# A change to a kernel

A Trainium2 kernel in raw Bass. Each change is traced through the code before it is run; then its result is given, and at the end why.

## The inputs

From the reference program:

~~~python
kernel_name = 'mk_decoder_postln_d1_seqx_r4_4de6a4'
~~~

The reference program's inputs, by name, type and shape:

~~~text
x: float32 [4, 512, 512]
itok_BxS_13_99985: int32 [4, 512]
ctx_2048: float32 [4, 512, 512]
L0_attn_Wq: float32 [512, 512]
L0_attn_Wk: float32 [512, 512]
L0_attn_Wv: float32 [512, 512]
L0_attn_Wo: float32 [512, 512]
L0_attn_Wg1: float32 [512, 32]
L0_attn_Wg2: float32 [32, 512]
L0_attn_norm_weight: float32 [512]
L0_ffn_gate_weight: float32 [128, 512]
L0_ffn_gate_up_proj: float32 [48, 384, 512]
L0_ffn_down_proj: float32 [48, 512, 192]
L0_ffn_old_to_new: int32 [128]
~~~

## The kernel

This version passes the check below. Parts that the changes do not touch are left out, as marked.

~~~python
from contextlib import ExitStack
import numpy as np
import concourse.bass as bass
from concourse import mybir
F32 = mybir.dt.float32
F32R = mybir.dt.float32r
BF16 = mybir.dt.bfloat16
F16 = mybir.dt.float16
I32 = mybir.dt.int32
U32 = mybir.dt.uint32
ALU = mybir.AluOpType
ACT = mybir.ActivationFunctionType
AX = mybir.AxisListType
P = 128
D = 512
KC = D // P
NB, SEQ = 4, 512
CH = SEQ // P
TOK = NB * SEQ
NT = TOK // P
H, HD = 16, 32
G = D // P
HG = P // HD
RANK = 32
# ... lines 25 to 34 left out
CAP = 192
HALF = CAP // 2
NA, NBB = 12, 16
GE = 8
NG = E2 // GE
ROW = D + E2
LAST = 8
LT = NT // LAST
SPARE = 2 * P
# ... lines 44 to 49 left out
SORT_PACK = [("before", P, (P,)), ("ids", P, (NT,)), ("tile_no", P, (SLOT_T,)), ("n_iota", P, (E2,)),
             ("ab_iota", P, (NA + NBB,)), ("place_no", GE * NA, (NBB,)), ("diag8", GE * NA, (GE,))]
# ... lines 52 to 54 left out
    for name, rows, shape in parts:
# ... lines 56 to 59 left out
def shape_constants():
# ... lines 61 to 70 left out
    cos, sin = np.cos(ang).astype(f), np.sin(ang).astype(f)
# ... lines 72 to 90 left out
def build(nc, d):
    with ExitStack() as ctx:
        def sb(name, shape, dt=F32):
            return ctx.enter_context(nc.sbuf_tensor(name, shape, dt))
        def sem(name):
            return ctx.enter_context(nc.semaphore(name))
        def sem2(name):
            return [sem(name + "_even"), sem(name + "_odd")]
        def unpack(name, parts):
# ... lines 100 to 102 left out
            for _, rows, shape in parts:
                n = int(np.prod(shape))
                part = pack[0:rows, at:at + n]
                if len(shape) == 2:
                    part = part.rearrange("p (a b) -> p a b", b=shape[1])
# ... lines 108 to 111 left out
        def whole(t):
            return t[(slice(None),) * len(t.shape)]
        arena = sb("arena", [P, ARENA])
        cut = [0]
        def take(name, shape, dt=F32):
# ... lines 117 to 119 left out
            part = arena[0:shape[0], at:at + words]
            if dt != F32:
                part = part.bitcast(dt)
            axes = "abcd"[:len(shape) - 1]
            if len(axes) == 1:
                return part
            return part.rearrange(f"p ({' '.join(axes)}) -> p {' '.join(axes)}", **dict(zip(axes[1:], shape[2:])))
# ... lines 127 to 132 stand in the diff
        before, ids, tile_no, n_iota, ab_iota, place_no, diag8 = unpack("sort_pack", SORT_PACK)
        raw = sb("raw", [P, 4, KC, D])
        w_hi = sb("w_hi", [P, 4, KC, D], F32R)
        w_lo = sb("w_lo", [P, 4, KC, D], F32R)
        x_hi = sb("x_hi", [P, KC, P], F32R); x_lo = sb("x_lo", [P, KC, P], F32R)
        o_hi = sb("o_hi", [P, KC, P], F32R); o_lo = sb("o_lo", [P, KC, P], F32R)
        gatew = sb("gatew", [OLD, D])
        o2n_i = sb("o2n_i", [OLD, 1], I32)
        ones = sb("ones", [P, P])
        zero = sb("zero", [P, D])
# ... lines 143 to 147 left out
        q_act = take("q_act", [P, D]); k_act = take("k_act", [P, D])
        rot1_q = take("rot1_q", [P, D]); rot1_k = take("rot1_k", [P, D])
        rot2_q = take("rot2_q", [P, D]); rot2_k = take("rot2_k", [P, D])
        q_rot = take("q_rot", [P, D]); k_rot = take("k_rot", [P, D])
# ... lines 152 to 164 left out
        gated = take("gated", [P, G, P])
        squares = take("squares", [P, G, P])
        ms_eps = take("ms_eps", [P, H]); rms_inv = take("rms_inv", [P, H])
        normed = take("normed", [P, G, P])
        r_wide = take("r_wide", [P, D])
# ... lines 170 to 245 left out
        place_token = take("place_token", [HALF, E2 + GE, 2], I32)
        xg = whole(w_lo).bitcast(F32).rearrange("p e k n -> p (e k n)")[0:HALF, 0:4 * 2 * ROW].rearrange("p (a h n) -> p a h n", a=4, h=2)
# ... lines 248 to 250 left out
        h_a = take("h_a", [P, 2, CAP])
        h_c = take("h_c", [P, 2, CAP])
# ... lines 253 to 258 stand in the diff
        PT, PX, PO, PM, PS = 0, 1, 2, 3, 4
        attn_in = sem("attn_in"); late_in = sem("late_in"); sort_in = sem("sort_in"); gate_in = sem("gate_in"); ctx_in = sem("ctx_in"); wv_in = sem2("wv_in"); wq_in = sem2("wq_in"); wk_in = sem2("wk_in"); wo_in = sem("wo_in")
        w_high = sem("w_high"); w_split = sem("w_split"); x_high = sem("x_high"); x_split = sem("x_split")
        o_high = sem("o_high")
        xT_in = sem2("xT_in")
        x_in = sem2("x_in")
        setup = sem("setup"); zeroed = sem("zeroed"); sort_v = sem("sort_v"); sort_p = sem("sort_p")
        slot_sorted = sem("slot_sorted"); slots_cleared = sem("slots_cleared"); slots_named = sem("slots_named"); name_set = sem("name_set")
        rows_cleared = sem("rows_cleared")
# ... lines 268 to 274 stand in the diff
        g1_made = sem("g1_made"); g1_copied = sem("g1_copied"); gate_made = sem("gate_made"); gate_sig = sem("gate_sig")
        scored = sem("scored"); masked = sem("masked")
        add_made = sem("add_made"); add_cut = sem("add_cut"); st_decayed = sem("st_decayed"); st_new = sem("st_new")
        o_made = sem("o_made"); o_gated = sem("o_gated"); squared = sem("squared"); ms_made = sem("ms_made")
        ms_plus = sem("ms_plus"); rms_made = sem("rms_made"); o_normed = sem("o_normed")
        r_spread = sem("r_spread"); r_turned = sem("r_turned"); wg2_high = sem("wg2_high"); wg2_split = sem("wg2_split"); g1_low = sem("g1_low"); oT_copied = sem("oT_copied"); wo_made = sem("wo_made")
        r1_made = sem("r1_made"); stat_made = sem("stat_made"); mv_made = sem("mv_made")
        ve_made = sem("ve_made"); rstd_made = sem("rstd_made"); x1_made = sem("x1_made"); x1_kept = sem2("x1_kept")
        slot_token_in = sem("slot_token_in"); x1_got = sem2("x1_got")
# ... lines 284 to 288 left out
        router_v = sem("router_v"); rstep = sem("weights_v"); w_inverted = sem("w_inverted"); es_made = sem("es_made"); routed = sem("routed"); x2_kept = sem2("x2_kept")
# ... lines 290 to 293 left out
        tab_masked = sem("tab_masked"); tab_step = sem("tab_step"); passed = sem("passed")
# ... lines 295 to 302 stand in the diff
                step(0, c, c == 0, False)
            with eng.Fori(0, NB - 1) as i:
                for c in range(2, CH):
# ... lines 306 to 314 left out
        def last_of(b, c):
            return (b, c - 1) if c else (b - 1, CH - 1)
        def at_least(eng, s, n):
            if not (isinstance(n, int) and n <= 0):
                eng.wait_ge(s, n)
# ... lines 320 to 353 left out
        def _(sp):
# ... lines 355 to 376 left out
            def spare_rows():
                for k in range(2):
                    r = TOK + k * P
                    sp.dma_start(x1_d[r:r + P, :], zero[:, :]).then_inc(x1_kept[k], 16)
# ... lines 381 to 386 stand in the diff
                sp.dma_start(x1_d[bass.ds(P * t, P), :], x1o[:, c % 2, :]).then_inc(x1_kept[c % 2], 16)
            def a_tile(b, c, first, last):
                t = 4 * b + c
                if not first and not last:
# ... lines 391 to 396 stand in the diff
                    sp.dma_start(whole(raw), d["ctxw"]).then_inc(ctx_in, 16)
                if not (isinstance(t, int) and t < 2):
                    store_x1(*last_of(*last_of(b, c)))
                    sp.dma_start(x_res[:, c % 2, :], d["x"][bass.ds(P * t, P), :]).then_inc(x_in[c % 2], 16)
# ... lines 401 to 405 left out
            def load_up(n, p, k):
                at_least(sp, gu_made[p], k)
                sp.dma_start(wgu[p], d["gu"][bass.ds(n, 1)].rearrange("a p k o -> (a p) k o"), max_dma_last_dim=2048).then_inc(gu_in[p], 16)
            def load_down(n, p, k):
                at_least(sp, dn_split[p], k)
                sp.dma_start(wdn[p][:, 0, :], d["dn"][bass.ds(n, 1), 0:P, :].rearrange("a p h -> (a p) h")).then_inc(dn_in[p], 16)
                sp.dma_start(wdn[p][P // 2:P, 1, :], d["dn"][bass.ds(n, 1), P:FI, :].rearrange("a p h -> (a p) h")).then_inc(dn_in[p], 16)
# ... lines 413 to 424 left out
            sp.dma_start(whole(wnat), x2_d[0:TOK, D:ROW].rearrange("(j p) n -> p j n", p=P)).then_inc(wnat_in, 16)
            def keep_places(g):
                rows = token_of_place_d[bass.ds(g * GE * CAP, GE * CAP), :]
                sp.wait_ge(tab_cut, g + 1)
                sp.dma_start(rows.rearrange("(r b) a -> r (b a)", b=NBB), tab_i[:, :]).then_inc(places_kept, 16)
            def read_places(g):
                rows = token_of_place_d[bass.ds(g * GE * CAP, GE * CAP), :]
# ... lines 432 to 441 left out
            experts(sp, load_expert, between)
# ... lines 443 to 452 stand in the diff
                sp.dma_start(d["out"][LT * q * P:LT * (q + 1) * P, :].rearrange("(j p) n -> p j n", p=P), y_all[:, js, :])\
                  .then_inc(out_kept, 16)
            sp.wait_ge(out_kept, 16 * LAST)
        @block.tensor
        def _(pe):
# ... lines 458 to 466 left out
            def project(n, made, read, times, b, c):
# ... lines 468 to 470 left out
                three_passes(ps[:, PX, :], x_hi, x_lo, w_hi[:, n], w_lo[:, n]).then_inc(made, 1)
# ... lines 472 to 485 left out
            def sum_squares(b, c):
                t = 4 * b + c
                pe.wait_ge(squared, t + 1)
                pe.wait_ge(masked, 4 * (t + 1))
# ... lines 490 to 501 stand in the diff
                pe.wait_ge(oT_copied, t + 1)
# ... lines 503 to 506 left out
                three_passes(ps[:, PM, :], o_hi, o_lo, w_hi[:, 3], w_lo[:, 3], between=between).then_inc(wo_made, 1)
            def pick_router():
                pe.wait_ge(pick_v, 2)
                pe.wait_ge(masked, G)
                for k in range(KC):
                    pe.matmul(ps[:, PS + 1, k * E2:(k + 1) * E2], gatew[:, k * P:(k + 1) * P], pick[:, :], start=True, stop=True)
                pe.matmul(ps[:, PS + 1, KC * E2:(KC + 1) * E2], ones[:, :], pick[:, :], start=True, stop=True).then_inc(sort_p, 1)
            def a_tile(b, c, first, last):
# ... lines 515 to 521 stand in the diff
                m.then_inc(q_turned, 1)
                if not last:
                    project_v(bn, cn)
                if not first:
                    sum_squares(*last_of(b, c))
                if isinstance(t, int) and t == 1:
# ... lines 528 to 531 left out
                pe.wait_ge(k_rotated, t + 1)
                pe.wait_ge(qT_copied, t + 1)
                pe.wait_ge(qT_decayed, t + 1)
                for g in range(G):
                    m = pe.transpose(ps[:, PT, g * P:(g + 1) * P], k_rot[:, g * P:(g + 1) * P], eye[:, :])
                m.then_inc(k_turned, 1)
                pe.wait_ge(g1_low, t + 1)
                if first:
                    pe.wait_ge(wg2_split, 1)
# ... lines 541 to 558 stand in the diff
                    pe.wait_ge(gate_sig, t + 1)
                    for g in range(G):
                        m = pe.matmul(ps[:, PM, g * P:(g + 1) * P], k_dec[:, c % 2, g * P:(g + 1) * P],
# ... lines 562 to 567 stand in the diff
                    pe.wait_ge(st_new, 3 * b + c)
                def from_state(i):
# ... lines 570 to 575 left out
                else:
                    project_o(*last_of(b, c), t, 3 * b + min(c + 1, 3), from_state)
                pe.wait_ge(v_copied, t + 1)
                pe.wait_ge(masked, 4 * t + G)
                for g in range(G):
                    for j in range(HG):
                        h = g * HG + j
# ... lines 583 to 603 stand in the diff
            pe.matmul(ps[:, PO, 0:E1 * NT], before, flat, start=True, stop=True)
            pe.matmul(ps[:, PO, 64:64 + E1 * NT], ones[:, :], flat, start=True, stop=True).then_inc(sort_p, 1)
# ... lines 606 to 612 stand in the diff
                return pe.value_load(eid_i[0:1, bass.ds(j, 1)], min_val=0, max_val=E1 - 1)
            def expert_part(w, e):
                return w[:, bass.ds(e, 1), :, :].rearrange("p a k n -> p (a k) n")
# ... lines 616 to 712 left out
            def c_down(p, k):
                pe.wait_ge(dn_split[p], k + 1)
                pe.wait_ge(h_split, 2 * k + p + 1)
# ... lines 716 to 723 left out
                m.then_inc(dn_made[p], 1)
            def c_expert(n, p, k, left, place, lap):
                first, last = is_first(n), left == 0
# ... lines 727 to 735 left out
        def _(act):
            def copy_v(b, c):
                t = 4 * b + c
                act.wait_ge(v_made, t + 1)
# ... lines 740 to 751 stand in the diff
                act.wait_ge(q_turned, t + 1)
                act.activation(whole(qT), ps[:, PT, :].rearrange("p (g t) -> p g t", g=G), ACT.Copy).then_inc(qT_copied, 1)
                if not last:
# ... lines 755 to 769 stand in the diff
                    act.activation(whole(o_hi), whole(normed), ACT.Copy).then_inc(o_high, 1)
                if not last:
                    silus(bn, cn, 1)
                if first:
# ... lines 774 to 776 left out
                if last:
                    act.wait_ge(ctx_in, 16)
                    act.wait_ge(k_made, NT)
# ... lines 780 to 783 left out
                act.activation(whole(squares), whole(gated), ACT.Square).then_inc(squared, 1)
            def spread_r(b, c):
                t = 4 * b + c
                act.wait_ge(rms_made, t + 1)
                at_least(act, r_turned, t)
                act.activation(r_wide[:, :].rearrange("p (h i) -> p h i", h=H), rms_inv[:, :].unsqueeze(2).to_broadcast([P, H, HD]),
                               ACT.Copy).then_inc(r_spread, 1)
# ... lines 791 to 804 left out
            act.activation(warm[:, :], minus_half[:, :], ACT.Silu)
            high_x(0, 0)
            for n, arrived in ((2, wv_in), (0, wq_in), (1, wk_in)):
                for i, half in enumerate(HALVES):
# ... lines 809 to 816 stand in the diff
            tiles_of_a(act, a_tile)
            spread_r(NB - 1, CH - 1)
            act.wait_ge(o_normed, NT)
            act.wait_ge(wo_made, NT - 1)
            act.activation(whole(o_hi), whole(normed), ACT.Copy).then_inc(o_high, 1)
# ... lines 822 to 828 left out
            def front(p, k):
                at_least(act, h1_made, 2 * (2 * k + p))
                for half in range(2):
                    cols = slice(half * HALF_D, (half + 1) * HALF_D)
                    act.wait_ge(s_made, 2 * (2 * k + p) + half + 1)
                    act.activation(s_act[:, cols], ps[:, BS + half, 0:HALF_D], ACT.Silu).then_inc(s_silu, 1)
# ... lines 835 to 868 left out
            def c_expert(n, p, k, left, place, lap):
                first, last = is_first(n), left == 0
# ... lines 871 to 898 left out
        def _(dve):
# ... lines 900 to 912 left out
            def place_tokens():
# ... lines 914 to 924 left out
                dve.tensor_tensor(whole(rank), whole(rank), whole(cum), ALU.add).then_inc(sort_v, 1)
                dve.wait_ge(sort_v, 8)
                dve.tensor_reduce(tiles[:, :], whole(lot), AX.X, ALU.add).then_inc(sort_v, 1)
                dve.tensor_tensor(whole(rank), whole(rank), whole(total), ALU.subtract).then_inc(sort_v, 1)
                dve.wait_ge(sort_v, 10)
                dve.tensor_tensor_scan(tiles_cum[:, :], ones[:, 0:E1], tiles[:, :], 0.0, ALU.mult, ALU.add).then_inc(sort_v, 1)
# ... lines 931 to 934 left out
                dve.tensor_scalar(start[:, :], start[:, :], float(P), None, ALU.mult).then_inc(sort_v, 1)
# ... lines 936 to 945 left out
                dve.tensor_reduce(dest[:, :], whole(rank).rearrange("p e j -> p j e"), AX.X, ALU.add).then_inc(sort_v, 1)
# ... lines 947 to 952 left out
                dve.scalar_tensor_tensor(dest_i[:, :], row_i[:, :], float(SLOT_T), slot_i[:, :], ALU.mult, ALU.add).then_inc(sort_v, 1)
# ... lines 954 to 959 left out
            def keep_router():
# ... lines 961 to 973 stand in the diff
                    s = sin[:, c, a * HD // 2:(a + 1) * HD // 2].unsqueeze(1).to_broadcast([P, H, HD // 2])
                    m = dve.tensor_tensor(rv[:, :, a, :], xv[:, :, 1 - a, :], s, ALU.mult)
# ... lines 976 to 985 stand in the diff
                    at_least(dve, k_decayed, 3 * b + c)
                dve.tensor_tensor(out[:, :], r1_[:, :], r2_[:, :], ALU.add).then_inc(done, 1)
            def plus_eps(b, c):
# ... lines 989 to 991 left out
                dve.tensor_scalar(ms_eps[:, :], ps[:, PS, 0:H], 1.0 / HD, 4 * RMS_EPS, ALU.mult, ALU.add).then_inc(ms_plus, 1)
            def low_g1(b, c):
                t = 4 * b + c
                dve.wait_ge(g1_copied, t + 1)
                part = slice(2 * RANK, 3 * RANK)
                dve.tensor_tensor(g1_parts[part, :], ps[part, PM, 0:P], g1_parts[part, :].bitcast(F32), ALU.subtract).then_inc(g1_low, 1)
            def norm_o(b, c):
                t = 4 * b + c
                dve.wait_ge(r_turned, t + 1)
                at_least(dve, oT_copied, t)
                dve.tensor_tensor(whole(normed), ps[:, PT, :].rearrange("p (g t) -> p g t", g=G), whole(gated), ALU.mult).then_inc(o_normed, 1)
            def low_o(b, c):
                t = 4 * b + c
                dve.wait_ge(o_high, t + 1)
                at_least(dve, wo_made, t)
                dve.tensor_tensor(whole(o_lo), whole(normed), whole(o_hi).bitcast(F32), ALU.subtract).then_inc(oT_copied, 1)
            def layer_norm1(b, c):
# ... lines 1009 to 1012 left out
                dve.tensor_tensor(r1[:, :], ps[:, PM, :], x_res[:, c % 2, :], ALU.add).then_inc(r1_made, 1)
# ... lines 1014 to 1019 left out
            def finish_x1(b, c):
# ... lines 1021 to 1023 left out
                dve.tensor_scalar(x1o[:, c % 2, :], r1[:, :], mv1[:, 0:1], rstd1[:, 0:1], ALU.subtract, ALU.mult).then_inc(x1_made, 1)
            def a_tile(b, c, first, last):
                t = 4 * b + c
                bn, cn = next_of(b, c)
# ... lines 1028 to 1030 left out
                if not (isinstance(t, int) and t < 2):
                    finish_x1(*last_of(*last_of(b, c)))
                if not first:
                    plus_eps(*last_of(b, c))
                low_g1(b, c)
                if first:
# ... lines 1037 to 1048 stand in the diff
                    at_least(dve, st_new, n)
                    dve.tensor_tensor(whole(state_add), ps[:, PM, :].rearrange("p (g t) -> p g t", g=G),
                                      block_diag[:, :].unsqueeze(1).to_broadcast([P, G, P]), ALU.mult).then_inc(add_cut, 1)
                    dve.wait_ge(add_cut, n + 1)
                    at_least(dve, o_made, t)
                    if c:
                        dve.wait_ge(st_decayed, 2 * b + c)
# ... lines 1056 to 1069 stand in the diff
                if last:
                    for e in range(E1 - 1):
# ... lines 1072 to 1074 left out
                at_least(dve, o_normed, t)
                dve.scalar_tensor_tensor(whole(gated), whole(tanh_gate), 1.0, ps[:, PO, :].rearrange("p (g t) -> p g t", g=G), ALU.add, ALU.mult).then_inc(o_gated, 1)
# ... lines 1077 to 1081 left out
            def low_x(b, c):
                t = 4 * b + c
                dve.wait_ge(x_high, t + 1)
                dve.tensor_tensor(whole(x_lo), xT[:, c % 2], whole(x_hi).bitcast(F32), ALU.subtract).then_inc(x_split, 1)
# ... lines 1086 to 1096 left out
            low_x(0, 0)
            for i, n in enumerate((2, 0, 1)):
                for h, half in enumerate(HALVES):
                    dve.wait_ge(w_high, 2 * i + h + 1)
# ... lines 1101 to 1111 stand in the diff
            dve.wait_ge(late_in, 80)
            tiles_of_a(dve, a_tile)
            plus_eps(NB - 1, CH - 1)
            norm_o(NB - 1, CH - 1)
            low_o(NB - 1, CH - 1)
            finish_x1(NB - 1, CH - 2)
# ... lines 1118 to 1121 left out
            def hidden(p, k, half):
# ... lines 1123 to 1126 left out
                dve.tensor_tensor(h1[:, cols], ps[:, BS + half, 0:HALF_D], s_act[:, cols], ALU.mult).then_inc(h1_made, 1)
            def route(p, k):
# ... lines 1129 to 1131 left out
                dve.tensor_tensor(logits[:, :], ps[:, BL, 0:E2], kept_bias[:, :], ALU.add).then_inc(router_v, 1)
# ... lines 1133 to 1138 left out
                dve.tensor_scalar(neg_max[:, :], top8[:, 0:1], -0.25, None, ALU.mult).then_inc(router_v, 1)
# ... lines 1140 to 1147 left out
            def route_weights(p, k, place):
# ... lines 1149 to 1151 left out
                dve.tensor_scalar(not_chosen[:, :], marked[:, :], TAKEN / 2, -1.0, ALU.is_le, ALU.add).then_inc(rstep, 1)
                dve.wait_ge(es_made, 2 * k + p + 1)
                r0 = 6 * j
                dve.tensor_scalar(es1[:, :], es[:, :], -1.0, 1.0, ALU.mult, ALU.add).then_inc(rstep, 1)
# ... lines 1156 to 1288 left out
            def keep_w(n, p, k, place):
                dve.wait_ge(c_turned[p], k + 1)
                at_least(dve, y_scaled[p], 2 * k)
                dve.tensor_copy(w_col[:, p, :], xg[:, place, :, bass.ds(n + D, 1)].rearrange("p h a -> p (h a)")).then_inc(w_copied[p], 1)
            def scale_y(p, k):
                dve.wait_ge(dn_made[p], k + 1)
                dve.wait_ge(w_copied[p], k + 1)
                at_least(dve, y_added[p], 32 * k)
                dve.tensor_scalar(ye[:, p, 1, :], ps[0:HALF, CY + 1, :], w_col[:, p, 1:2], None, ALU.mult).then_inc(y_scaled[p], 1)
            def c_expert(n, p, k, left, place, lap):
                first, last = is_first(n), left == 0
                dve.wait_ge(g_made, 2 * (2 * k + p) + 1)
                at_least(dve, dn_made[p], k)
                dve.tensor_tensor(h_a[:, p, :], ps[:, CG, CAP:2 * CAP], g_a[:, :], ALU.mult).then_inc(h_made, 1)
                dve.wait_ge(g_made, 2 * (2 * k + p) + 2)
                dve.tensor_tensor(h_c[HI, p, :], ps[HI, CG + 1, 0:CAP], g_c[HI, :], ALU.mult).then_inc(h_made, 1)
# ... lines 1305 to 1310 left out
                dve.wait_ge(dn_high, 2 * k + p + 1)
                dve.tensor_tensor(wdn_lo[p][:, 0, :], wdn[p][:, 0, :], wdn_hi[p][:, 0, :].bitcast(F32), ALU.subtract)
                dve.tensor_tensor(wdn_lo[p][LO, 1, :], wdn[p][HI, 1, :], wdn_hi[p][HI, 1, :].bitcast(F32), ALU.subtract)\
                   .then_inc(dn_split[p], 1)
                dve.wait_ge(h_high, 2 * k + p + 1)
                dve.tensor_tensor(ha_lo[:, p, :], h_a[:, p, :], ha_hi[:, p, :].bitcast(F32), ALU.subtract)
                dve.tensor_tensor(hc[HI, p, :], h_c[HI, p, :], hc_hi[HI, p, :].bitcast(F32), ALU.subtract).then_inc(h_split, 1)
# ... lines 1318 to 1321 left out
            def shift_of(q):
                js = slice(LT * q, LT * (q + 1))
# ... lines 1324 to 1330 stand in the diff
                dve.wait_ge(stat_made, NT + SLOT_T + q + 1)
                for j in range(LT * q, LT * (q + 1)):
# ... lines 1333 to 1336 left out
                dve.tensor_scalar(ve3[:, LT * q:LT * (q + 1)], mv3[:, LT * q:LT * (q + 1), 1], LN_EPS, None, ALU.add).then_inc(ve_made, 1)
                if q:
                    shift_of(q - 1)
            shift_of(LAST - 1)
# ... lines 1341 to 1352 stand in the diff
                pool.tensor_tensor(k_dec[:, c % 2, :].rearrange("p (h i) -> p h i", h=H), k_rot[:, :].rearrange("p (h i) -> p h i", h=H),
                                   dk[:, :].unsqueeze(2).to_broadcast([P, H, HD]), ALU.mult).then_inc(k_decayed, 1)
            def rstd1_of(b, c):
# ... lines 1356 to 1358 left out
                pool.tensor_scalar(ve1[:, :], mv1[:, 1:2], 1.0, LN_EPS, ALU.mult, ALU.add).then_inc(ve_made, 1)
# ... lines 1360 to 1362 left out
            def name_slots(t):
# ... lines 1364 to 1366 left out
                pool.tensor_copy(name_of[:, :], ids_i[:, bass.ds(t, 1)]).then_inc(name_set, 1)
# ... lines 1368 to 1371 left out
            def a_tile(b, c, first, last):
                t = 4 * b + c
                bn, cn = next_of(b, c)
                if not first:
                    rms_of(*last_of(b, c))
                if 0 < c < CH - 1:
# ... lines 1378 to 1391 stand in the diff
                    rstd1_of(*last_of(b, c))
            def rms_of(b, c):
                t = 4 * b + c
                pool.wait_ge(ms_plus, t + 1)
                at_least(pool, r_spread, t)
# ... lines 1397 to 1404 stand in the diff
            rstd1_of(NB - 1, CH - 1)
            def gather(j, p, k, place):
# ... lines 1407 to 1409 left out
                pool.indirect_dma_start(out=x1g[:, place, :], out_offset=None, in_=x1_d,
                                        in_offset=bass.IndirectOffsetOnAxis(ap=slot_token[:, j:j + 1].bitcast(U32), axis=0)).then_inc(x1_got[p], 16)
            def scatter(j, p, k, place):
# ... lines 1413 to 1418 left out
                pool.indirect_dma_start(out=y_d, out_offset=bass.IndirectOffsetOnAxis(ap=slot_token[:, j:j + 1].bitcast(U32), axis=0),
                                        in_=x2o[:, place, 0:D], in_offset=None).then_inc(y_seeded[p], 16)
            def b_tile(j, p, k, left, place):
# ... lines 1422 to 1427 left out
                pool.tensor_scalar(ve2[:, :], mv2[:, 1:2], 1.0, LN_EPS, ALU.mult, ALU.add).then_inc(ve_made, 1)
# ... lines 1429 to 1435 stand in the diff
            gather(1, 1, 0, 1)
# ... lines 1437 to 1440 left out
            def c_gather(n):
# ... lines 1442 to 1446 left out
                for h in range(2):
                    pool.indirect_dma_start(out=xg[:, place, h, :], out_offset=None, in_=x2_d,
                                            in_offset=bass.IndirectOffsetOnAxis(ap=place_token[:, n, h:h + 1].bitcast(U32), axis=0))\
                        .then_inc(got[place], 16)
# ... lines 1451 to 1462 stand in the diff
                c_gather(n)
            for n in range(E2):
                if n + 3 < E2:
                    if (n + 3) % GE == 0:
                        pool.wait_ge(place_token_in, 16 * ((n + 3) // GE + 1))
                    c_gather(n + 3)
# ... lines 1469 to 1476 stand in the diff
def kernel(**inputs):
    import concourse.bacc as bacc
    from concourse.bass_utils import run_bass_kernel_spmd as run
    a = {k: np.asarray(v) for k, v in inputs.items()}
    x = a["x"].reshape(TOK, D)
    def rows(w):
# ... lines 1483 to 1510 left out
~~~

## The check

Each version is built for the chip and then run in the instruction-level simulator with its race detector on. The run must end, and the outputs must be finite and agree with the reference within bounds. A version can fail by a data race, a semaphore race, a deadlock, NaN or inf, wrong values, a read of memory that it has not written, or a refusal by the build. The simulator fills memory that was never written with NaN and refuses most reads of bytes that still belong to an earlier tile.

## Change 1, to the kernel above

~~~diff
--- before.py
+++ after.py
@@ -127,6 +127,7 @@
         x1_d = nc.dram_tensor("x1_rows", (TOK + SPARE, D), F32, kind="Internal").ap()
         x2_d = nc.dram_tensor("x2_rows", (TOK + SPARE, ROW), F32, kind="Internal").ap()
         y_d = nc.dram_tensor("y_rows", (TOK + SPARE, D), F32, kind="Internal").ap()
+        y2_d = nc.dram_tensor("y2_rows", (TOK + SPARE, D), F32, kind="Internal").ap()
         token_of_slot_d = nc.dram_tensor("token_of_slot", (SLOTS, 1), I32, kind="Internal").ap()
         token_of_place_d = nc.dram_tensor("token_of_place", ((E2 + GE) * CAP, 1), I32, kind="Internal").ap()
         eye, cos, sin, dk, lam, nw, dq, block_diag, wg1 = unpack("attn_pack", ATTN_PACK)
@@ -253,6 +254,7 @@
         ye = take("ye", [HALF, 2, 2, D])
         cut[0] = 0
         y_all = take("y_all", [P, NT, D])
+        y2_all = whole(w_lo).bitcast(F32).rearrange("p e k n -> p (e k) n")
         stat3 = sb("stat3", [P, NT, 6]); mv3 = sb("mv3", [P, NT, 2]); ve3 = sb("ve3", [P, NT]); rstd3 = sb("rstd3", [P, NT])
         shift3 = sb("shift3", [P, NT])
         ps = ctx.enter_context(nc.psum_tensor("ps", [P, 8, 512], F32))
@@ -268,7 +270,7 @@
         v_made = sem("v_made"); q_made = sem("q_made"); k_made = sem("k_made")
         v_copied = sem("v_copied")
         q_silu = sem("q_silu"); k_silu = sem("k_silu")
-        q_r1 = sem("q_r1"); k_r1 = sem("k_r1"); q_r2 = sem("q_r2"); k_r2 = sem("k_r2")
+        q_r2 = sem("q_r2"); k_r2 = sem("k_r2")
         q_rotated = sem("q_rotated"); k_rotated = sem("k_rotated"); k_decayed = sem("k_decayed")
         q_turned = sem("q_turned"); k_turned = sem("k_turned")
         qT_copied = sem("qT_copied"); qT_decayed = sem("qT_decayed"); kT_copied = sem("kT_copied")
@@ -295,8 +297,9 @@
         gu_in = sem2("gu_in"); dn_in = sem2("dn_in"); place_token_in = sem("place_token_in")
         got = [sem("got_" + str(i)) for i in range(4)]; c_turned = sem2("c_turned"); c_copied = sem("c_copied"); w_copied = sem2("w_copied")
         gu_made = sem2("gu_made"); g_made = sem("g_made"); h_made = sem("h_made")
-        dn_made = sem2("dn_made"); dn_split = sem2("dn_split"); dn_high = sem("dn_high"); h_high = sem("h_high"); h_split = sem("h_split"); y_scaled = sem2("y_scaled"); y_added = sem2("y_added"); y_seeded = sem2("y_seeded")
-        y_in = [sem("y_in_" + str(q)) for q in range(4)]; shift_made = sem("shift_made")
+        dn_made = sem2("dn_made"); dn_split = sem2("dn_split"); dn_high = sem("dn_high"); h_high = sem("h_high"); h_split = sem("h_split"); y_scaled = sem2("y_scaled"); y_added = sem2("y_added"); y_seeded = sem2("y_seeded"); y_cleared = sem("y_cleared")
+        r3_too = sem("r3_too"); r3_made = sem("r3_made"); y2_in = sem2("y2_in")
+        y_in = sem2("y_in"); shift_made = sem("shift_made")
         out_made = sem("out_made"); out_kept = sem("out_kept")
         def tiles_of_a(eng, step):
             for c in range(2):
@@ -381,6 +384,7 @@
                     sp.dma_start(x2_d[r:r + P, 0:D], zero[:, :]).then_inc(rows_cleared, 16)
                     sp.dma_start(x2_d[r:r + P, D:ROW], zero[:, 0:E2]).then_inc(rows_cleared, 16)
                     sp.dma_start(y_d[r:r + P, :], zero[:, :]).then_inc(rows_cleared, 16)
+                    sp.dma_start(y2_d[r:r + P, :], zero[:, :]).then_inc(rows_cleared, 16)
             def store_x1(b, c):
                 t = 4 * b + c
                 sp.wait_ge(x1_made, t + 1)
@@ -391,6 +395,7 @@
                     bn, cn = next_of(b, c)
                     sp.wait_ge(g1_made, t)
                     sp.dma_start(xT[:, cn % 2], d["xT"][bass.ds(t + 1, 1)].rearrange("a p k t -> (a p) k t")).then_inc(xT_in[cn % 2], 16)
+                sp.dma_start(y2_d[bass.ds(P * t, P), :], zero[:, :]).then_inc(y_cleared, 16)
                 if isinstance(t, int) and t == 1:
                     spare_rows()
                     sp.wait_ge(w_split, W_PARTS)
@@ -443,10 +448,11 @@
             sp.wait_ge(places_kept, 16 * (NG + 1))
             for p in range(2):
                 sp.wait_ge(y_added[p], 32 * (E2 // 2))
-            for q in range(LAST):
-                at_least(sp, y_in[q % 4], 16 * (q // 4))
-                sp.dma_start(y_all[:, LT * q:LT * (q + 1), :], y_d[LT * q * P:LT * (q + 1) * P, :].rearrange("(j p) n -> p j n", p=P))\
-                  .then_inc(y_in[q % 4], 16)
+                rows_d, rows, arrived = ((y_d, y_all, y_in), (y2_d, y2_all, y2_in))[p]
+                for q in range(LAST):
+                    at_least(sp, arrived[q % 2], 16 * (q // 2))
+                    sp.dma_start(rows[:, LT * q:LT * (q + 1), :], rows_d[LT * q * P:LT * (q + 1) * P, :].rearrange("(j p) n -> p j n", p=P))\
+                      .then_inc(arrived[q % 2], 16)
             for q in range(LAST):
                 js = slice(LT * q, LT * (q + 1))
                 sp.wait_ge(out_made, q + 1)
@@ -490,12 +496,12 @@
                 for g in range(G):
                     m = pe.matmul(ps[:, PS, g * HG:(g + 1) * HG], squares[:, g, :], block_diag[:, 0:P:HD], start=True, stop=True)
                 m.then_inc(ms_made, 1)
-            def turn_r(b, c):
+            def turn_r(b, c, read, times):
                 t = 4 * b + c
                 pe.wait_ge(r_spread, t + 1)
-                at_least(pe, kT_copied, t + 2 if not isinstance(t, int) or t < NT - 1 else NT)
+                pe.wait_ge(read, times)
                 for g in range(G):
-                    m = pe.transpose(ps[:, PT, g * P:(g + 1) * P], r_wide[:, g * P:(g + 1) * P], eye[:, :])
+                    m = pe.transpose(ps[:, PX, g * P:(g + 1) * P], r_wide[:, g * P:(g + 1) * P], eye[:, :])
                 m.then_inc(r_turned, 1)
             def project_o(b, c, now, cuts, between=None):
                 t = 4 * b + c
@@ -515,7 +521,6 @@
                 t = 4 * b + c
                 bn, cn = next_of(b, c)
                 pe.wait_ge(q_rotated, t + 1)
-                at_least(pe, o_normed, t - 1)
                 at_least(pe, kT_copied, t)
                 for g in range(G):
                     m = pe.transpose(ps[:, PT, g * P:(g + 1) * P], q_rot[:, g * P:(g + 1) * P], eye[:, :])
@@ -541,18 +546,18 @@
                 for g in range(G):
                     m = pe.matmul(ps[:, PM, g * P:(g + 1) * P], wg2_parts[:, g * P:(g + 1) * P], g1_parts[:, :], start=True, stop=True)
                 m.then_inc(gate_made, 1)
-                pe.wait_ge(kT_copied, t + 1)
+                if not first:
+                    turn_r(*last_of(b, c), *((k_silu, t + 1) if last else (q_silu, t + 2)))
                 at_least(pe, masked, 4 * t)
                 at_least(pe, ms_plus, t)
                 if isinstance(t, int) and t == 1:
                     pe.wait_ge(pick_v, 4)
+                pe.wait_ge(kT_copied, t + 1)
                 for g in range(G):
                     for j in range(HG):
                         rows = slice(j * HD, (j + 1) * HD)
                         m = pe.matmul(ps[:, PS + j, g * P:(g + 1) * P], kT[rows, g, :], qT[rows, g, :], start=True, stop=True)
                 m.then_inc(scored, 1)
-                if not first:
-                    turn_r(*last_of(b, c))
                 if c < CH - 1:
                     pe.wait_ge(k_decayed, 3 * b + c + 1)
                     pe.wait_ge(v_copied, t + 1)
@@ -562,6 +567,7 @@
                                       v[:, c % 2, g * P:(g + 1) * P], start=True, stop=True)
                     m.then_inc(add_made, 1)
                 if not last:
+                    at_least(pe, o_normed, t)
                     project_k(bn, cn)
                 at_least(pe, o_gated, t)
                 if c:
@@ -583,21 +589,19 @@
                         m = pe.matmul(ps[j * HD:(j + 1) * HD, PO, g * P:(g + 1) * P], v[:, c % 2, h * HD:(h + 1) * HD], weighted[:, h, :],
                                       start=(c == 0), stop=True, skip_group_check=True)
                 m.then_inc(o_made, 1)
-            def first_project(n, part, made):
+            def first_project(n, part, bank, made):
                 for i, (lhs, rhs) in enumerate(((x_hi, w_hi[:, n]), (x_hi, w_lo[:, n]), (x_lo, w_hi[:, n]))):
                     for k in range(KC):
                         if i < 2 and k % 2 == 0:
                             pe.wait_ge((w_high, w_split)[i], part + k // 2 + 1)
                         if i == 2 and k == 0:
                             pe.wait_ge(x_split, 1)
-                        m = pe.matmul(ps[:, PX, :], lhs[:, k, :], rhs[:, k, :], start=(i == 0 and k == 0), stop=(i == 2 and k == KC - 1))
+                        m = pe.matmul(ps[:, bank, :], lhs[:, k, :], rhs[:, k, :], start=(i == 0 and k == 0), stop=(i == 2 and k == KC - 1))
                 m.then_inc(made, 1)
             pe.wait_ge(x_high, 1)
-            first_project(2, 0, v_made)
-            pe.wait_ge(v_copied, 1)
-            first_project(0, 2, q_made)
-            pe.wait_ge(q_silu, 1)
-            first_project(1, 4, k_made)
+            first_project(2, 0, PX, v_made)
+            first_project(0, 2, PS + 2, q_made)
+            first_project(1, 4, PS + 3, k_made)
             pe.wait_ge(sort_v, 3)
             pe.wait_ge(setup, 2)
             flat = onehot[:, :, :].rearrange("p e j -> p (e j)")
@@ -606,7 +610,7 @@
             pe.wait_ge(attn_in, 16)
             tiles_of_a(pe, a_tile)
             sum_squares(NB - 1, CH - 1)
-            turn_r(NB - 1, CH - 1)
+            turn_r(NB - 1, CH - 1, o_normed, NT - 1)
             project_o(NB - 1, CH - 1, NT - 1, 3 * NB)
             BT, BS, BH, BY, BX, BL = 0, 1, 3, 4, 6, 7
             def expert_of(j):
@@ -740,12 +744,12 @@
                 if not (isinstance(t, int) and t < 2):
                     act.wait_ge(o_made, t - 1)
                 act.activation(v[:, c % 2, :], ps[:, PX, :], ACT.Copy).then_inc(v_copied, 1)
-            def silus(b, c, which):
+            def silus(b, c, which, bank=PX):
                 t = 4 * b + c
                 buf, made, done, free = ((q_act, q_made, q_silu, q_rotated), (k_act, k_made, k_silu, k_rotated))[which]
                 act.wait_ge(made, t + 1)
                 at_least(act, free, t)
-                act.activation(buf[:, :], ps[:, PX, :], ACT.Silu).then_inc(done, 1)
+                act.activation(buf[:, :], ps[:, bank, :], ACT.Silu).then_inc(done, 1)
             def a_tile(b, c, first, last):
                 t = 4 * b + c
                 bn, cn = next_of(b, c)
@@ -755,15 +759,15 @@
                     copy_v(bn, cn)
                 act.wait_ge(g1_made, t + 1)
                 act.activation(g1_parts[:, :], ps[0:3 * RANK, PM, 0:P], ACT.Copy).then_inc(g1_copied, 1)
+                if not first:
+                    spread_r(*last_of(b, c))
+                if not last:
+                    silus(bn, cn, 0)
                 act.wait_ge(k_turned, t + 1)
                 act.activation(whole(kT), ps[:, PT, :].rearrange("p (g t) -> p g t", g=G), ACT.Copy).then_inc(kT_copied, 1)
-                if not first:
-                    spread_r(*last_of(b, c))
                 act.wait_ge(gate_made, t + 1)
                 at_least(act, o_gated, t)
                 act.activation(whole(tanh_gate), ps[:, PM, :].rearrange("p (g t) -> p g t", g=G), ACT.Tanh, scale=0.5).then_inc(gate_sig, 1)
-                if not last:
-                    silus(bn, cn, 0)
                 if not first:
                     act.wait_ge(o_normed, t)
                     at_least(act, wo_made, t - 1)
@@ -809,8 +813,8 @@
                     act.wait_ge(arrived[i], 16)
                     act.activation(w_hi[:, n, half], raw[:, n, half], ACT.Copy).then_inc(w_high, 1)
             copy_v(0, 0)
-            silus(0, 0, 0)
-            silus(0, 0, 1)
+            silus(0, 0, 0, PS + 2)
+            silus(0, 0, 1, PS + 3)
             high_x(0, 1)
             act.wait_ge(late_in, 80)
             act.activation(wg2_parts[:, :], wg2[:, :], ACT.Copy).then_inc(wg2_high, 1)
@@ -961,13 +965,15 @@
                 dve.wait_ge(sort_p, 2)
                 dve.tensor_copy(whole(router).rearrange("p k n -> p (k n)"), ps[:, PS + 1, 0:KC * E2]).then_inc(pick_v, 1)
                 dve.tensor_scalar(kept_bias[:, :], ps[:, PS + 1, KC * E2:(KC + 1) * E2], -1.0, -NEG, ALU.add, ALU.mult).then_inc(pick_v, 1)
-            def sines(b, c, which):
-                t = 4 * b + c
-                x, r2_, done, second, rotated = (
-                    (q_act, rot2_q, q_silu, q_r2, q_rotated),
-                    (k_act, rot2_k, k_silu, k_r2, k_rotated))[which]
+            def turns(b, c, which):
+                t = 4 * b + c
+                x, r1_, r2_, done, second, rotated = (
+                    (q_act, rot1_q, rot2_q, q_silu, q_r2, q_rotated),
+                    (k_act, rot1_k, rot2_k, k_silu, k_r2, k_rotated))[which]
                 dve.wait_ge(done, t + 1)
                 at_least(dve, rotated, t)
+                dve.tensor_tensor(r1_[:, :].rearrange("p (h i) -> p h i", h=H), x[:, :].rearrange("p (h i) -> p h i", h=H),
+                                  cos[:, c, :].unsqueeze(1).to_broadcast([P, H, HD]), ALU.mult)
                 xv = x[:, :].rearrange("p (h a i) -> p h a i", a=2, i=HD // 2)
                 rv = r2_[:, :].rearrange("p (h a i) -> p h a i", a=2, i=HD // 2)
                 for a in range(2):
@@ -976,10 +982,9 @@
                 m.then_inc(second, 1)
             def rotated_sum(b, c, which):
                 t = 4 * b + c
-                r1_, r2_, out, one, two, done, turned = (
-                    (rot1_q, rot2_q, q_rot, q_r1, q_r2, q_rotated, q_turned),
-                    (rot1_k, rot2_k, k_rot, k_r1, k_r2, k_rotated, k_turned))[which]
-                dve.wait_ge(one, t + 1)
+                r1_, r2_, out, two, done, turned = (
+                    (rot1_q, rot2_q, q_rot, q_r2, q_rotated, q_turned),
+                    (rot1_k, rot2_k, k_rot, k_r2, k_rotated, k_turned))[which]
                 dve.wait_ge(two, t + 1)
                 at_least(dve, turned, t)
                 if which:
@@ -1037,12 +1042,14 @@
                     place_tokens()
                 if isinstance(t, int) and t == 1:
                     keep_router()
+                if not first:
+                    norm_o(*last_of(b, c))
                 dve.wait_ge(scored, t + 1)
                 for j in range(HG):
                     dve.tensor_tensor(by_place(weighted)[:, j], ps[:, PS + j, :].rearrange("p (g t) -> p g t", g=G), by_place(decay)[:, j],
                                       ALU.mult).then_inc(masked, 1)
                 if not first:
-                    norm_o(*last_of(b, c))
+                    low_o(*last_of(b, c))
                 if c < CH - 1:
                     n = 3 * b + c
                     dve.wait_ge(add_made, n + 1)
@@ -1056,14 +1063,12 @@
                         dve.tensor_tensor(state[:, c % 2], whole(state_add), whole(state_dec), ALU.add).then_inc(st_new, 1)
                     else:
                         dve.tensor_copy(state[:, c % 2], whole(state_add)).then_inc(st_new, 1)
-                if not first:
-                    low_o(*last_of(b, c))
                 if not last:
-                    sines(bn, cn, 0)
+                    turns(bn, cn, 0)
                 if not last:
                     rotated_sum(bn, cn, 0)
                 if not last:
-                    sines(bn, cn, 1)
+                    turns(bn, cn, 1)
                     rotated_sum(bn, cn, 1)
                 if split_ahead(b, c):
                     low_x(*next_of(bn, cn))
@@ -1101,11 +1106,11 @@
                     dve.tensor_tensor(w_lo[:, n, half], raw[:, n, half], w_hi[:, n, half].bitcast(F32), ALU.subtract).then_inc(w_split, 1)
             sort_tokens()
             dve.wait_ge(attn_in, 16)
-            sines(0, 0, 0)
+            turns(0, 0, 0)
             rotated_sum(0, 0, 0)
-            sines(0, 0, 1)
+            low_x(0, 1)
+            turns(0, 0, 1)
             rotated_sum(0, 0, 1)
-            low_x(0, 1)
             dve.wait_ge(wg2_high, 1)
             mid = slice(RANK, 2 * RANK)
             dve.tensor_tensor(wg2_parts[mid, :], wg2[mid, :], wg2_parts[mid, :].bitcast(F32), ALU.subtract).then_inc(wg2_split, 1)
@@ -1324,7 +1329,11 @@
                 dve.wait_ge(rstd_made, NT + SLOT_T + q + 1)
                 dve.scalar_tensor_tensor(shift3[:, js], mv3[:, js, 0], -1.0, rstd3[:, js], ALU.mult, ALU.mult).then_inc(shift_made, 1)
             for q in range(LAST):
-                dve.wait_ge(y_in[q % 4], 16 * (q // 4 + 1))
+                dve.wait_ge(y_in[q % 2], 16 * (q // 2 + 1))
+                dve.wait_ge(y2_in[q % 2], 16 * (q // 2 + 1))
+                dve.tensor_tensor(y_all[:, LT * q, :], y_all[:, LT * q, :], y2_all[:, LT * q, :], ALU.add).then_inc(r3_made, 1)
+                dve.wait_ge(r3_made, q + 1)
+                dve.wait_ge(r3_too, q + 1)
                 for j in range(LT * q, LT * (q + 1)):
                     m = dve.bn_stats(stat3[:, j, :], y_all[:, j, :])
                 m.then_inc(stat_made, 1)
@@ -1341,12 +1350,6 @@
         @block.gpsimd
         def _(pool):
             pool.memset(minus_half[:, :], -0.5).then_inc(setup, 1)
-            def cosines(b, c, which):
-                t = 4 * b + c
-                x, r1_, silu_, one = ((q_act, rot1_q, q_silu, q_r1), (k_act, rot1_k, k_silu, k_r1))[which]
-                pool.wait_ge(silu_, t + 1)
-                pool.tensor_tensor(r1_[:, :].rearrange("p (h i) -> p h i", h=H), x[:, :].rearrange("p (h i) -> p h i", h=H),
-                                   cos[:, c, :].unsqueeze(1).to_broadcast([P, H, HD]), ALU.mult).then_inc(one, 1)
             def decay_k(b, c):
                 pool.wait_ge(k_rotated, 4 * b + c + 1)
                 at_least(pool, add_made, 3 * b + max(c - 1, 0))
@@ -1378,14 +1381,11 @@
                     pool.wait_ge(st_new, 3 * b + c)
                     pool.tensor_tensor(whole(state_dec), state[:, (c - 1) % 2], lam[:, :].unsqueeze(2).to_broadcast([P, G, P]),
                                        ALU.mult).then_inc(st_decayed, 1)
-                if not last:
-                    cosines(bn, cn, 0)
                 if first:
                     pool.wait_ge(sort_v, 22)
                     pool.wait_ge(slots_cleared, 16)
                 name_slots(t)
                 if not last:
-                    cosines(bn, cn, 1)
                     if cn < CH - 1:
                         decay_k(bn, cn)
                 if not first:
@@ -1397,8 +1397,6 @@
                 settle(pool)
                 pool.tensor_tensor(rms_inv[:, :], ms_eps[:, :], minus_half[:, :], ALU.pow).then_inc(rms_made, 1)
             pool.wait_ge(attn_in, 16)
-            cosines(0, 0, 0)
-            cosines(0, 0, 1)
             decay_k(0, 0)
             tiles_of_a(pool, a_tile)
             rms_of(NB - 1, CH - 1)
@@ -1429,7 +1427,7 @@
                 pool.wait_ge(ve_made, NT + 2 * k + p + 1)
                 pool.tensor_tensor(rstd2[:, :], ve2[:, :], minus_half[:, 0:1], ALU.pow).then_inc(rstd_made, 1)
             pool.wait_ge(slot_token_in, 16)
-            pool.wait_ge(rows_cleared, 3 * 16 * SPARE // P)
+            pool.wait_ge(rows_cleared, 4 * 16 * SPARE // P)
             pool.wait_ge(x1_kept[0], 16 * (NT // 2 + 1))
             pool.wait_ge(x1_kept[1], 16 * (NT // 2 + 1))
             gather(0, 0, 0, 0)
@@ -1451,12 +1449,12 @@
             def c_scatter(n, p, k):
                 at_least(pool, y_added[p], 32 * k)
                 pool.wait_ge(y_scaled[p], 2 * (k + 1))
-                at_least(pool, y_added[1 - p], 32 * (k + p))
                 settle(pool)
                 for h in range(2):
-                    pool.indirect_dma_start(out=y_d, out_offset=bass.IndirectOffsetOnAxis(ap=place_token[:, n, h:h + 1].bitcast(U32), axis=0),
+                    pool.indirect_dma_start(out=(y_d, y2_d)[p], out_offset=bass.IndirectOffsetOnAxis(ap=place_token[:, n, h:h + 1].bitcast(U32), axis=0),
                                             in_=ye[:, p, h, :], in_offset=None, compute_op=ALU.add).then_inc(y_added[p], 16)
             pool.wait_ge(place_token_in, 16)
+            pool.wait_ge(y_cleared, 16 * NT)
             pool.wait_ge(y_seeded[0], 16 * (SLOT_T - SLOT_T // 2))
             pool.wait_ge(y_seeded[1], 16 * (SLOT_T // 2))
             for n in range(3):
@@ -1469,8 +1467,15 @@
                 if n:
                     c_scatter(n - 1, *before_it(n % 2, n // 2))
             c_scatter(E2 - 1, 1, E2 // 2 - 1)
+            def last_sum(q):
+                pool.wait_ge(y_in[q % 2], 16 * (q // 2 + 1))
+                pool.wait_ge(y2_in[q % 2], 16 * (q // 2 + 1))
+                pool.tensor_tensor(y_all[:, LT * q + 1, :], y_all[:, LT * q + 1, :], y2_all[:, LT * q + 1, :], ALU.add).then_inc(r3_too, 1)
+            last_sum(0)
             for q in range(LAST):
                 js = slice(LT * q, LT * (q + 1))
+                if q < LAST - 1:
+                    last_sum(q + 1)
                 pool.wait_ge(ve_made, NT + SLOT_T + q + 1)
                 settle(pool)
                 pool.tensor_tensor(rstd3[:, js], ve3[:, js], minus_half[:, 0:LT], ALU.pow).then_inc(rstd_made, 1)
~~~

### Trace

1. The hunks in order.
- `y2_d`: new DRAM rows.
- `y2_all`: view of `w_lo`, where `xg` also lies.
- Semaphores: `q_r1`, `k_r1` go; `y_cleared`, `r3_too`, `r3_made`, `y2_in` come; `y_in` shrinks to two.
- SP: spare rows and all rows of `y2_d` are zeroed; the final loads run per parity `p`.
- PE: `turn_r` writes bank PX in place of PT, takes a wait pair, and moves before the scores; the q transpose drops its `o_normed` wait; `project_k` gains one; `first_project` takes a bank.
- ACT: `spread_r` and the q `silus` move before the `kT` copy; the first silus read PS+2 and PS+3.
- DVE: `turns` takes over the cosine product; `norm_o` moves before the masking, `low_o` before the state; `low_x(0, 1)` moves; the last sum is added.
- Pool: cosines go; scatters split over `y_d` and `y2_d`; `last_sum` is added.

2. Opening banks. v goes to PX=1, q to PS+2=6, k to PS+3=7. The silus read `PS + 2` and `PS + 3` after `q_made` and `k_made`. Sorting writes PO. The first scores, into PS..PS+3, follow `q_rotated`, which follows `q_silu`, and `k_rotated`, which follows `k_silu`. This closes.

3. Does the new order hang at t=1? PE does the q transpose, `project_v`, `sum_squares`, the k transpose, the gate matmuls, then `turn_r`. ACT copies g1, runs `spread_r` (wait `rms_made` 1), then q silu, then `kT`. `rms_made` needs `ms_plus`, which needs `ms_made` from `sum_squares`, earlier on PE. `turn_r` waits `q_silu >= 3`, the silu of tile 2's q. The call to project that q is in a left-out line, but nothing printed after `turn_r` issues it, and `project_k` follows. DVE's `norm_o` waits `r_turned 1`, and `turn_r` needs neither the masking nor `o_normed` at that point. No cycle appears in the printed lines. At t=15 the pair is `k_silu, 16`, met by tile 15's k silu one tile before.

4. Who protects PX? `turn_r(t-1)` writes PX after the q silu has read it; `project_k` writes PX after `o_normed >= t`. On the tail, `turn_r(15)` waits `o_normed >= 15`. The waits are consistent with `norm_o` being the reader of PX.

5. Which bank does `norm_o` actually read? Its line is `dve.tensor_tensor(whole(normed), ps[:, PT, :]...`, with `dve.wait_ge(r_turned, t + 1)` before it. No hunk covers it: the hunk at 976 ends inside `rotated_sum`, and the next DVE hunk starts at 1037 in `a_tile`, where only the call moves. So the transposed `r_wide` now lands in bank 1 while the only printed reader takes bank 0.

6. What does bank 0 hold then? At t=1, PE's last write to PT before `turn_r(0)` is the transpose of `k_rot` for tile 1. The Trainium skill's TensorE page says matmuls complete in program order, so `r_turned` 1 implies that this transpose has landed. `norm_o(0)` therefore forms `normed = kT(tile 1) * gated(tile 0)` where `r * gated` is due. At a middle tile t=8 it is kT of tile 8 times the gated output of tile 7. On the tail, `norm_o(15)` takes kT of tile 15. All 16 tiles are wrong and finite: the bank was fully written.

7. Is the misplaced read also an unordered one? The next PE write to PT is the q transpose of tile t+1, which waits `q_rotated >= t+2`. DVE makes that in `rotated_sum(bn, cn, 0)` of tile t, behind `norm_o(t-1)` in DVE's queue, which the PSUM page calls strict FIFO; moreover `low_o(t-1)`, also before it, waits `o_high`, which ACT gives after `o_normed >= t`. So the write comes after the read. The k transpose is before it by step 6. ACT's `kT` copy also reads PT, and nothing orders it with `norm_o`: two reads of one bank. The PSUM page warns that such reads collide on the chip. Whether the simulator counts read against read is not stated, so this stays a lesser possibility.

8. Do wrong values reach the output? `normed` feeds `o_hi` and `o_lo`, then `project_o` into PM, then `r1`, LayerNorm and `x1`, routing, `y`, `out`. The factor should be a per-head inverse RMS; a rotated key value of varying sign stands in. The normalisation later cannot undo that, since it rescales a sum with `x_res` over the whole row.

9. Rotation: `turns` issues r1 with no increment, then the sines; `m.then_inc(second, 1)` is on the last. `rotated_sum` waits `q_r2`, which lies behind r1 in the FIFO. `q_act` reuse is held by `q_rotated`. This closes.

10. Clears: `y_cleared` gets 16 tiles × 16 = `16 * NT`; `rows_cleared` gets 4 DMAs × 2 × 16 = 128 = `4 * 16 * SPARE // P`. Both counts agree. The y2 clear at t=0 reads `zero` with no wait in the printed lines; whether SP waits on `zeroed` earlier is in a left-out part.

11. Scatters: parity p always adds to its own array and waits `y_added[p] >= 32k`, so adds of different experts to one array stay serial. Dropping `y_added[1 - p]` is covered by the split.

12. Final loads: at p=0 SP waits only `y_added[0]` in full, then writes `y_all`, arena words 0 to 8191, while expert E2-1 may still use phase C buffers such as `ye[:, 1]`. Do those lie in that range? The offsets rest on `cut` in lines left out, so an overlap is open, not shown. The y2 load follows both waits. `xg` reads are finished by then, since each scatter waits `y_scaled`, behind `dn_made` and `w_copied`.

13. Last sum: `y_in[q % 2] >= 16 * (q // 2 + 1)`, and SP holds the second load on each parity until the first has arrived, so no two in flight share a semaphore. DVE sums slice 2q and Pool 2q+1; DVE waits `r3_made` and `r3_too` at q+1 before `bn_stats`. `last_sum(q+1)` precedes the wait for `ve_made`, without a cycle. This closes.

14. Weighing: the certain fault, on every schedule, is `norm_o` reading PT while `turn_r` writes PX; it gives finite wrong products in every tile. The read-read meeting in PT and the early `y_all` load are possible races that the printed lines do not establish. The forecast is a run that ends with finite outputs outside the bounds.

Verdict before the run: it gives wrong values (chance of passing: 3 in 100).

### Result

The version failed with a data race.

~~~text
PsumBankConflict: PSUM bank conflict (core 0): DVE READ(ps) and the earlier Activation READ(ps) both use PSUM bank 0, partitions 0-31, and nothing orders them: the earlier instruction is Activation instruction #32 and engine DVE is only synchronized with Activation instructions through #31.
Prior Instruction I-4711 : ACT Activation wait:S[k_turned]>=2 out=[dt.float32@arena_set+10240:[[19200, 128], [1, 512]]] in=[dt.float32@ps_set:[[4096, 128], [1, 512]], 0, 1, 0] func=ActivationFunctionType.Copy  update:S[kT_copied]++1
Current Instruction I-5741 : DVE TensorTensor wait:S[r_turned]>=1 out=[dt.float32@arena_set+16928:[[19200, 128], [1, 512]]] in=[dt.float32@ps_set:[[4096, 128], [1, 512]], dt.float32@arena_set+15872:[[19200, 128], [1, 512]]] op=AluOpType.mult  update:S[o_normed]++1
~~~

## Trying a fix

Steps 5 and 7 found this: DVE I-5741, waiting `r_turned` 1, is `norm_o(0)` still reading PT, bank 0, against ACT's `kT` copy I-4711. A repair must read PX, where `turn_r` now writes; ordering the two reads would keep step 6's wrong values.

~~~diff
--- before.py
+++ after.py
@@ -1005,5 +1005,5 @@
                 dve.wait_ge(r_turned, t + 1)
                 at_least(dve, oT_copied, t)
-                dve.tensor_tensor(whole(normed), ps[:, PT, :].rearrange("p (g t) -> p g t", g=G), whole(gated), ALU.mult).then_inc(o_normed, 1)
+                dve.tensor_tensor(whole(normed), ps[:, PX, :].rearrange("p (g t) -> p g t", g=G), whole(gated), ALU.mult).then_inc(o_normed, 1)
             def low_o(b, c):
                 t = 4 * b + c
~~~

`norm_o` then reads what `r_turned` announces. The q silu precedes `turn_r`, and `project_k` waits for `o_normed`, so bank 1 has no unordered neighbour; on the tail `project_o` waits `oT_copied`, behind the read, before bank 1 is reused as BS. No count or space changes. The main remaining risk is step 12: the even `y_all` load starts before the last odd expert ends, and the arena offsets are left out. Chance of passing: 80 in 100.

The patched version passed the check.

The run confirms that reading PX removes the reported conflict and that the outputs agree with the reference; the patched version was not run on a chip. The patch cures the fault: `norm_o` takes the turned `r_wide`, with no wait added and no part of the change given up. The early `y_all` load of step 12 passed with the rest, but no run tested that hunk alone, and its arena offsets remain left out. The call that projects q and the first lines of `project` are left out too, so the try's claim that bank 1 has no unordered neighbour rests partly on lines that are not printed.

## Why change 1 failed

The PSUM page gives the rule: two engines may not use one bank and quadrant unordered, reads against reads included. It measured ScalarE and VectorE reads colliding on trn2, with wrong data. Before the change, `turn_r` stood after the scores, behind `pe.wait_ge(kT_copied, t + 1)`, and `norm_o` ran after the masking, behind `scored`; both came after the `kT` copy. After it, `turn_r` stands before that wait and `norm_o` before `scored`, so the `r_turned` that `norm_o` waits for no longer implies that the copy is done.

The trace in hindsight. Step 7 went wrong in its weighing. It found the very pair, "ACT's `kT` copy also reads PT, and nothing orders it with `norm_o`", then left it "a lesser possibility" because "Whether the simulator counts read against read is not stated". The result counts it as a data race. The pair is met at tile 1, before any output is compared, so step 14's ranking and its forecast of a run that ends fall too. Its "possible races that the printed lines do not establish" is false of this pair, since the printed waits show that nothing orders it. The wrong values of steps 5 to 8 are real in the code, but the failing run stopped before they could be compared.



Step 12's open question about the early `y_all` load concerns lines that the patched version keeps. It passed the check, which does not settle the chip.

To carry over. When a producer moves to another PSUM bank, check that each reader moved with it, and then list every other engine that uses the old or the new bank, readers too, with the wait that orders each pair. An unordered pair of reads by two engines on one bank and quadrant is a conflict in its own right and can be met before wrong values are compared.
